# A change to a kernel

A Trainium2 kernel in raw Bass. Each change is traced through the code before it is run; then its result is given, and at the end why.

## The inputs

From the reference program:

~~~python
kernel_name = 'mk_flamingo_gated_d1_seqx_r4_db9ae3'
~~~

The reference program's inputs, by name, type and shape:

~~~text
x: float32 [16, 256, 256]
ctx_1024: float32 [16, 77, 256]
fside_Bx16xSxS2_0: float32 [16, 16, 256, 77]
fside_SxS2_0: float32 [256, 77]
mask_BxS2_bf0: bool [16, 77]
g_xattn: float32 [1]
g_ffn: float32 [1]
L0_xattn_Wq: float32 [256, 256]
L0_xattn_bq: float32 [256]
L0_xattn_Wk: float32 [256, 256]
L0_xattn_bk: float32 [256]
L0_xattn_Wv: float32 [256, 256]
L0_xattn_bv: float32 [256]
L0_xattn_Wo: float32 [256, 256]
L0_xattn_bo: float32 [256]
L0_ffn_shared_up: float32 [2, 128, 256]
L0_ffn_shared_down: float32 [2, 256, 128]
L0_ffn_routed_up: float32 [16, 128, 256]
L0_ffn_routed_down: float32 [16, 256, 128]
L0_ffn_router_w: float32 [16, 256]
~~~

## The kernel

This version passes the check below. Parts that the changes do not touch are left out, as marked.

~~~python
from contextlib import ExitStack
import concourse.bass as bass
from concourse import mybir
F32 = mybir.dt.float32
FR = mybir.dt.float32r
U8 = mybir.dt.uint8
U32 = mybir.dt.uint32
ALU = mybir.AluOpType
ACT = mybir.ActivationFunctionType
X = mybir.AxisListType.X
B, T, E = 16, 256, 256
H, D, S = 16, 16, 77
N_SHARED, N_ROUTED, TOP_K, HID = 2, 16, 4, 128
NE = N_SHARED + N_ROUTED
LN_EPS = 1e-5
SCALE = D ** -0.5
# ... lines 17 to 21 left out
C = E // P
HPC = H // C
QH = 4
QN = H // QH
QW = QH * S
HS = H * S
NCH = -(-HS // P)
HSP = NCH * P
SPLIT = -(-HPC * S // P)
FIRST2 = HPC * S // P
NSLOT = SPLIT + NCH - FIRST2
HB = 3
LAG = 2
CTX = B * S
# ... lines 36 to 61 stand in the diff
K_UNITS = [(m, sum(KW[:i]), KW[i]) for i in range(len(KW)) for m in range(C)]
V_UNITS = B // 2
V_PIECES = []
for _h in range(H):
    _r = _h * S
    while _r < (_h + 1) * S:
        _k = _r // P
        _n = min((_h + 1) * S, (_k + 1) * P) - _r
        _slot = _k if _h < HPC else SPLIT + _k - FIRST2
        V_PIECES.append((_h, _r - _h * S, _n, _slot, _r % P))
# ... lines 72 to 80 stand in the diff
    KV_ORDER += [("V", i) for i in V_AT if V_AT[i] == _pos]
def full_kv(what, i):
    return KV_ORDER.index((what, i)) + 1
def block_program(nc, x, ctxT, mask, attn_mask, g_x, g_f, wkvT, wqoT, bqk, bo, bv, wffn, wr, ident_c, pick_c, iota_c,
                  out):
    with ExitStack() as es:
        def sb(name, shape, dt=F32):
            return es.enter_context(nc.sbuf_tensor(name, shape, dt))
        def sem(name):
            return es.enter_context(nc.semaphore(name))
        def f32(ap):
            return ap.bitcast(F32)
        k_scr = nc.dram_tensor("k_scr", [2, C, P, CTX], F32, kind="Internal").ap()
        v_scr = nc.dram_tensor("v_scr", [V_UNITS, S, 2, 2 * E], F32, kind="Internal").ap()
        x1_scr = nc.dram_tensor("x1_scr", [G, P, TILES * E], F32, kind="Internal").ap()
        w_ffn = sb("w_ffn", [P, 2, NE, 4 * P], FR)
        w_qo = sb("w_qo", [P, 2, 2, C * E], FR)
        w_rt = sb("w_rt", [P, 2, C * N_ROUTED], FR)
        pick = sb("pick", [P, N_ROUTED, P], FR)
        k_blk = sb("k_blk", [P, 2, C, HPC * S], FR)
        v_blk = sb("v_blk", [P, 2, NSLOT, P], FR)
        p_t = sb("p_t", [P, 2, NCH, 2 * P], FR)
        scr = sb("scr", [P, 2, HSP])
# ... lines 104 to 109 left out
        xn = sb("xn", [P, TILES, E])
        x_in = sb("x_in", [P, TILES, E])
        x_res = sb("x_res", [P, TILES, E])
        x_out = sb("x_out", [P, TILES, E])
# ... lines 114 to 116 left out
        am = sb("am", [P, 2, S])
        mask_u = sb("mask_u", [P, BPG * S], U8)
        mask_f = sb("mask_f", [P, BPG, S])
        am_b = sb("am_b", [P, BPG, 2, S])
        b_qk = sb("b_qk", [P, 2 * C])
        bo_b = sb("bo_b", [P, E])
        bv_b = sb("bv_b", [P, E])
# ... lines 124 to 132 left out
        mx = sb("mx", [P, 2, H])
        den = sb("den", [P, 2, H])
        rden = sb("rden", [P, 2, H])
# ... lines 136 to 146 left out
        ctx_raw = scr[:, :, 0:CTX]
        late = 13
        ctx_t = [w_ffn[:, l, late:, :].rearrange("p k n -> p (k n)")[:, 0:C * CTX].rearrange("p (c n) -> p c n", c=C)
                 for l in (HI, LO)]
        v_st = w_ffn[:, :, late - 2:late, :]
# ... lines 152 to 156 left out
        lg_t = scr[0:N_ROUTED, 1, 0:TOK]
        ffn_t = scr[:, 0, 0:C * TOK].rearrange("p (c n) -> p c n", c=C)
        w_stage = [gel[:, :, :].rearrange("p a n -> p (a n)"), x_out[:, :, :].rearrange("p a n -> p (a n)")]
        banks = [es.enter_context(nc.psum_tensor(f"bank{k}", [P, 512], F32)) for k in range(NBANK)]
# ... lines 161 to 164 left out
        bank_full = [sem(f"bank_full{k}") for k in range(NBANK)]
        bank_free = [sem(f"bank_free{k}") for k in range(NBANK)]
        bias_in, am_in = sem("bias_in"), sem("am_in")
        ident_in, consts_in, ctx_in, kv_in, qo_in, small_in = (sem(s) for s in (
            "ident_in", "consts_in", "ctx_in", "kv_in", "qo_in", "small_in"))
        ctx_rest_in, ctx_rest_lo, kv_full, kv_free = (sem(s) for s in (
            "ctx_rest_in", "ctx_rest_lo", "kv_full", "kv_free"))
        ctx_hi, ctx_lo, kv_hi, kv_lo, qo_hi, qo_lo = (sem(s) for s in (
            "ctx_hi", "ctx_lo", "kv_hi", "kv_lo", "qo_hi", "qo_lo"))
        k_hi, v_hi, v_lo = (sem(s) for s in ("k_hi", "v_hi", "v_lo"))
        k_stored = sem("k_stored")
        v_stored = [sem("v_stored0"), sem("v_stored1")]
        w_in = [sem("w_in0"), sem("w_in1")]
        w_hi, w_lo, zeroed, picked, tan_done, tbo_done = (sem(s) for s in (
            "w_hi", "w_lo", "zeroed", "picked", "tan_done", "tbo_done"))
        x_loaded, mask_loaded, mask_neg, mask_ready = (sem(s) for s in (
            "x_loaded", "mask_loaded", "mask_neg", "mask_ready"))
        ln_stats, ln_aggr, ln_var, ln_rstd, xn_ready, xr_ready = (sem(s) for s in (
# ... lines 183 to 188 stand in the diff
        x2_hi, x2_lo = sem("x2_hi"), sem("x2_lo")
        up_full, up_read, gate_full, gated, h_hi, h_lo, down_done = (sem(s) for s in (
            "up_full", "up_read", "gate_full", "gated", "h_hi", "h_lo", "down_done"))
        ffn_read, fout_full, fout_added = sem("ffn_read"), sem("fout_full"), sem("fout_added")
        xo_loaded, x1_stored, out_stored = sem("xo_loaded"), sem("x1_stored"), sem("out_stored")
        x_v = x.rearrange("(g t p) e -> g p t e", t=TILES, p=P)
        out_v = out.rearrange("(g t p) e -> g p t e", t=TILES, p=P)
        x1_v = x1_scr.rearrange("g p (t e) -> g p t e", t=TILES)
# ... lines 197 to 204 left out
            return isinstance(g, int) and g < 0
        def kv_bank(what, i):
            return kv_ps[(full_kv(what, i) - 1) % len(kv_ps)]
        block = es.enter_context(nc.Block())
        @block.sync
        def _(sp):
            def load_blocks_k(b):
                for h8 in range(HPC):
# ... lines 213 to 224 stand in the diff
                for h8 in range(HPC):
                    sp.dma_start(f32(k_blk[D * h8:D * h8 + D, :, :, S * h8:S * h8 + S]).rearrange("p l c s -> p (l c) s"),
                                 f32(k_st[D * h8:D * h8 + D, :, :, 0:S]).rearrange("p l c s -> p (l c) s"))\
                        .then_inc(kblk_loaded, 16)
                store_k(0)
                sp.wait_ge(v_lo, 1)
                for h, s0, n, slot, p0 in V_PIECES:
                    c0 = D * (h % HPC)
                    sp.dma_start(f32(v_blk[p0:p0 + n, :, slot, c0:c0 + D]),
                                 f32(v_st[s0:s0 + n, :, 0, D * h:D * h + D])).then_inc(vblk_loaded, 16)
                store_v(0)
            def store_k(i):
                off, w = sum(KW[:i]), KW[i]
# ... lines 238 to 240 left out
            def store_v(i):
                sp.wait_ge(v_lo, i + 1)
                sp.dma_start(v_scr[i], f32(v_st[0:S, :, i % 2, :])).then_inc(v_stored[i % 2], 16)
# ... lines 244 to 252 left out
            sp.dma_start(mask_u[:, :], mask_v[0:1, :].to_broadcast([P, BPG * S])).then_inc(mask_loaded, 16)
# ... lines 254 to 260 left out
            def body(g, n, ffn=True, ahead=True):
                for pos in HALVES:
                    if before_all(g):
                        for i in K_AT:
                            if pos == K_AT[i]:
                                store_k(i)
                        for i in V_AT:
                            if pos == V_AT[i]:
                                store_v(i)
                    if pos == AT["S1"] + 0.5:
                        u = ("S1", QN - 1)
                        sp.wait_ge(zeroed, 5)
                        sp.wait_ge(bank_full[BANK[u]], full_count(u, n))
                        if before_all(g):
                            sp.wait_ge(k_stored, 16)
                        load_blocks_k(2 * n + 1)
                        if ffn:
                            sp.wait_ge(x1_stored, 16 * g + 16)
                            sp.wait_ge(zeroed, 5)
                            sp.wait_ge(out_stored, 16 * g + 16)
# ... lines 281 to 292 stand in the diff
                        sp.wait_ge(bank_full[BANK[u]], full_count(u, n))
                        load_blocks_k(2 * n + 2)
                    if pos == AT["PV1"] and ahead:
                        sp.wait_ge(zeroed, 5)
                        sp.wait_ge(xr_ready, n + 1)
                        sp.wait_ge(zeroed, 5)
                        sp.wait_ge(xn_ready, 8 * n + 4)
                        sp.dma_start(x_in[:, :, :], x_v[bass.ds(n + 1, 1)].rearrange("o p t e -> (o p) t e"))\
                            .then_inc(x_loaded, 16)
                        sp.wait_ge(zeroed, 5)
# ... lines 303 to 315 stand in the diff
                        sp.dma_start(x1_v[bass.ds(n, 1)].rearrange("o p t e -> (o p) t e"), x_res[:, :, :])\
                            .then_inc(x1_stored, 16)
                if ffn:
                    store_rows(g)
            def store_rows(g):
                sp.wait_ge(zeroed, 5)
                sp.wait_ge(fout_added, 2 * g + 4)
                sp.dma_start(out_v[bass.ds(g, 1)].rearrange("o p t e -> (o p) t e"), x_out[:, :, :])\
                    .then_inc(out_stored, 16)
            body(-1, 0, ffn=False)
# ... lines 326 to 337 left out
        def _(act):
# ... lines 339 to 343 left out
            def keys_hi(j):
                for i, (m, off, w) in enumerate(K_UNITS[C * j:C * j + C], C * j):
                    act.wait_ge(kv_full, full_kv("K", i))
                    if m == 0 and j == 1:
                        act.wait_ge(kblk_loaded, 16 * HPC)
# ... lines 349 to 352 left out
            def values_hi(i):
                act.wait_ge(kv_free, full_kv("V", i))
                if i == 2:
                    act.wait_ge(vblk_loaded, 16 * len(V_PIECES))
                if i >= 2:
                    act.wait_ge(v_stored[i % 2], 16 * (i // 2))
                nc.scalar.activation(v_st[0:S, HI, i % 2, :], v_f[0:S, i % 2, :], ACT.Copy).then_inc(v_hi, 1)
# ... lines 360 to 376 left out
            def take_xt(u, n):
                act.wait_ge(bank_full[BANK[u]], full_count(u, n))
                nc.scalar.activation(xo_t[:, HI, u[1], :], bank(u)[:, :], ACT.Copy).then_inc(xt_hi, 1)
            def take_q(u, n):
                act.wait_ge(bank_full[BANK[u]], full_count(u, n))
                nc.scalar.activation(q_t[:, HI, u[1], :], bank(u)[:, :], ACT.Identity,
                                     bias=b_qk[:, u[1]:u[1] + 1]).then_inc(q_hi, 1)
            def exps(t, n):
                act.wait_ge(shifted, 4 * n + t + 1)
                nc.scalar.activation(scr[:, t % 2, 0:HS], scr[:, t % 2, 0:HS], ACT.Exp).then_inc(exp_done, 1)
            def take_pt(u, n):
                t, i = int(u[0][2]), u[1]
                k = min(4, NCH - 4 * i)
                act.wait_ge(bank_full[BANK[u]], full_count(u, n))
# ... lines 391 to 393 left out
            def take_o(u, n):
                j = int(u[0][2])
                act.wait_ge(bank_full[BANK[u]], full_count(u, n))
                nc.scalar.activation(xo_t[:, HI, :, T * j:T * j + T], bank(u)[:, :].rearrange("p (c n) -> p c n", c=C),
                                     ACT.Copy).then_inc(ot_hi, 1)
            def take_logits(u, n):
                act.wait_ge(bank_full[BANK[u]], full_count(u, n))
                nc.scalar.activation(lg_t, bank(u)[0:N_ROUTED, :], ACT.Copy).then_inc(bank_free[BANK[u]], 1)
            def router_exp(n):
                act.wait_ge(bank_free[BANK[("RT", 0)]], full_count(("RT", 0), n))
                nc.scalar.activation(r_exp[:, :, :], r_exp[:, :, :], ACT.Exp).then_inc(r_exped, 1)
            def take_gates(u, n):
                act.wait_ge(bank_full[BANK[u]], full_count(u, n))
                nc.scalar.activation(gate_t[0:2 * N_ROUTED, :], bank(u)[0:2 * N_ROUTED, :], ACT.Copy)\
                    .then_inc(bank_free[BANK[u]], 1)
            def take(u, n):
                if u[0] in ("XT", "X2"):
                    take_xt(u, n)
                elif u[0] == "Q":
                    take_q(u, n)
                elif u[0][:2] == "PT":
                    take_pt(u, n)
                elif u[0][:2] == "PV":
                    take_o(u, n)
                elif u[0] == "R":
                    take_logits(u, n)
# ... lines 420 to 426 stand in the diff
                        exps(t, n)
                if pos == AT["GATE"]:
                    router_exp(n)
                if pos == AT["HAND"]:
                    hand_over(n)
            def next_attention(pos, n):
                for u in units_at(pos, AHEAD):
                    take(u, n)
            def hand_over(n):
                if before_all(n - 1):
                    act.wait_ge(k_stored, 16 * len(KW))
                else:
                    act.wait_ge(up_full, NE * n)
                act.wait_ge(xt_hi, 4 * n + 4)
                nc.scalar.activation(x2_t[:, HI, :, :], f32(xo_t[:, HI, :, :]), ACT.Copy).then_inc(x2_hi, 1)
            def gelu(e, g):
                act.wait_ge(up_full, NE * g + e + 1)
                act.wait_ge(h_lo, NE * g + e + 1)
                nc.scalar.activation(gel[:, e % 2, :], up_ps[e % 2][:, :], ACT.Gelu).then_inc(up_read, 1)
            def hidden_hi(e, g):
                if e % NE < N_SHARED:
                    act.wait_ge(up_read, NE * g + e + 3)
                else:
                    act.wait_ge(gated, N_ROUTED * g + e - N_SHARED + 2)
                act.wait_ge(down_done, NE * g + e + 1)
                nc.scalar.activation(hid[:, e % HB, HI, :], gel[:, e % 2, :], ACT.Copy).then_inc(h_hi, 1)
            def take_ffn(g):
                act.wait_ge(down_done, NE * g + NE + HB)
                for m in range(C):
                    nc.scalar.activation(ffn_t[:, m, :], dn_ps[m][:, :], ACT.Copy, scale=g_tan[:, 1:2])\
# ... lines 457 to 469 stand in the diff
                            next_attention(pos, n + 1)
                        if before_all(g):
                            context_and_weights(pos)
            def context_and_weights(pos):
                for j in K_AT:
                    if pos == K_AT[j]:
                        keys_hi(j)
                for i in V_AT:
                    if pos == V_AT[i]:
                        values_hi(i)
                for p in W_AT:
                    if pos == W_AT[p]:
# ... lines 482 to 488 left out
            for pos in HALVES:
                next_attention(pos, 0)
                if pos == AHEAD["XT"]:
# ... lines 492 to 498 left out
            body(-1, 0, ffn=False)
# ... lines 500 to 502 left out
            body(G - 1, G, attend=False, ahead=False)
        @block.vector
        def _(dve):
            nc.vector.memset(neg_half[:, :], -0.5).then_inc(zeroed, 1)
            nc.vector.memset(f32(k_blk[:, :, :, :]), 0.0).then_inc(zeroed, 1)
            nc.vector.memset(f32(v_blk[:, :, :, :]), 0.0).then_inc(zeroed, 1)
            nc.vector.memset(scr[:, :, HS:HSP], 0.0).then_inc(zeroed, 1)
            nc.vector.memset(f32(gate_t[:, :]), 0.0).then_inc(zeroed, 1)
# ... lines 511 to 518 left out
            def keys_lo(j):
                for i, (m, off, w) in enumerate(K_UNITS[C * j:C * j + C], C * j):
# ... lines 521 to 524 left out
            def values(i):
# ... lines 526 to 528 left out
                nc.vector.tensor_tensor(v_f[0:S, i % 2, :].rearrange("p (j n) -> p j n", j=2),
                                        kv_bank("V", i)[0:S, :].rearrange("p (j n) -> p j n", j=2),
                                        bc_mid(bv_b[0:S, :], 2), ALU.add).then_inc(kv_free, 1)
# ... lines 532 to 554 left out
            def take_xt(u, n):
                dve.wait_ge(xt_hi, 4 * n + (2 if u[0] == "X2" else 0) + u[1] + 1)
                nc.vector.tensor_tensor(xo_t[:, LO, u[1], :], bank(u)[:, :], f32(xo_t[:, HI, u[1], :]),
                                        ALU.subtract).then_inc(bank_free[BANK[u]], 1)
            def take_q(u, n):
                m = u[1]
                dve.wait_ge(q_hi, 2 * n + m + 1)
                nc.vector.scalar_tensor_tensor(out=q_t[:, LO, m, :], in0=bank(u)[:, :], scalar=b_qk[:, m:m + 1],
                                               in1=f32(q_t[:, HI, m, :]), op0=ALU.add, op1=ALU.subtract)\
                    .then_inc(bank_free[BANK[u]], 1)
            def take_scores(u, n):
                t, i = int(u[0][1]), u[1]
                s = scr[:, t % 2, 0:HS].rearrange("p (h s) -> p h s", h=H)
                if t == 0 and i == 0:
                    dve.wait_ge(mask_ready, 2 * n + 2)
                dve.wait_ge(bank_full[BANK[u]], full_count(u, n))
                nc.vector.scalar_tensor_tensor(out=s[:, QH * i:QH * i + QH, :],
# ... lines 572 to 583 stand in the diff
                s = scr[:, t % 2, 0:HS].rearrange("p (h s) -> p h s", h=H)
                dve.wait_ge(exp_done, 4 * n + t + 1)
                nc.vector.tensor_reduce(den[:, t % 2, :], s, X, ALU.add).then_inc(sum_done, 1)
                dve.wait_ge(sum_done, 4 * n + t + 1)
                nc.vector.reciprocal(rden[:, t % 2, :], den[:, t % 2, :]).then_inc(rden_done, 1)
            def take_pt(u, n):
                t, i = int(u[0][2]), u[1]
                k = min(4, NCH - 4 * i)
                dve.wait_ge(pt_hi, 12 * n + 3 * t + i + 1)
                nc.vector.tensor_tensor(p_t[:, LO, 4 * i:4 * i + k, P * (t % 2):P * (t % 2) + P],
                                        bank(u)[:, 0:k * P].rearrange("p (k n) -> p k n", k=k),
                                        f32(p_t[:, HI, 4 * i:4 * i + k, P * (t % 2):P * (t % 2) + P]),
                                        ALU.subtract).then_inc(bank_free[BANK[u]], 1)
            def take_o(u, n):
                j = int(u[0][2])
                dve.wait_ge(ot_hi, 2 * n + j + 1)
                nc.vector.tensor_tensor(xo_t[:, LO, :, T * j:T * j + T],
                                        bank(u)[:, :].rearrange("p (c n) -> p c n", c=C),
                                        f32(xo_t[:, HI, :, T * j:T * j + T]), ALU.subtract)\
                    .then_inc(bank_free[BANK[u]], 1)
            def residual(u, n):
                i = u[1]
                dve.wait_ge(xr_ready, n + 1)
                dve.wait_ge(bank_full[BANK[u]], full_count(u, n))
                nc.vector.scalar_tensor_tensor(out=x_res[:, 2 * i:2 * i + 2, :],
                                               in0=bank(u)[:, :].rearrange("p (t n) -> p t n", t=2),
                                               scalar=g_tan[:, 0:1], in1=x_res[:, 2 * i:2 * i + 2, :],
                                               op0=ALU.mult, op1=ALU.add).then_inc(bank_free[BANK[u]], 1)
            def shift_logits(n):
                u = ("RT", 0)
                lg = bank(u)[:, :].rearrange("p (t n) -> p t n", t=TILES)[:, :, 0:N_ROUTED]
                base = ROUTER_STEPS * n
                dve.wait_ge(bank_full[BANK[u]], full_count(u, n))
                nc.vector.tensor_reduce(r_max[:, :], lg, X, ALU.max).then_inc(router, 1)
                dve.wait_ge(router, base + 1)
                nc.vector.tensor_tensor(r_exp[:, :, :], lg, bc_last(r_max[:, :], N_ROUTED), ALU.subtract)\
                    .then_inc(bank_free[BANK[u]], 1)
            def gates(n):
                base = ROUTER_STEPS * n
                dve.wait_ge(r_exped, n + 1)
                nc.vector.tensor_reduce(r_sum[:, :], r_exp[:, :, :], X, ALU.add).then_inc(router, 1)
# ... lines 625 to 645 left out
                nc.vector.tensor_reduce(r_sel[:, :, :], r_eq[:, :, :, :], X, ALU.max).then_inc(router, 1)
# ... lines 647 to 654 left out
            def take(u, n):
                if u[0] in ("XT", "X2"):
                    take_xt(u, n)
                elif u[0] == "Q":
                    take_q(u, n)
                elif u[0][:2] == "PT":
                    take_pt(u, n)
                elif u[0][:2] == "PV":
                    take_o(u, n)
                elif u[0][0] == "S":
                    take_scores(u, n)
# ... lines 666 to 678 stand in the diff
                    layer_norm(x_res, n, 1)
                if pos == AT["GATE"]:
                    shift_logits(n)
                if pos == AT["PICK"]:
                    gates(n)
                if pos == AT["HAND"]:
                    hand_over(n)
            def next_attention(pos, n):
                if pos == AHEAD["LN1"]:
                    dve.wait_ge(x_loaded, 16 * n + 16)
                    layer_norm(x_in, n, 0)
                    if before_all(n - 1):
                        dve.wait_ge(am_in, 16)
                    additive_mask(n)
                for u in units_at(pos, AHEAD):
                    take(u, n)
            def hand_over(n):
                if before_all(n - 1):
                    dve.wait_ge(k_stored, 16 * len(KW))
                else:
                    dve.wait_ge(up_full, NE * n)
                for c in range(C):
                    dve.wait_ge(bank_free[BANK[("X2", c)]], full_count(("X2", c), n))
                nc.vector.tensor_copy(x2_t[:, LO, :, :], f32(xo_t[:, LO, :, :])).then_inc(x2_lo, 1)
            def gate(e, g):
                if e >= N_SHARED:
                    dve.wait_ge(up_read, NE * g + e + 3)
                    dve.wait_ge(gate_full, N_ROUTED * g + e - N_SHARED + 1)
                    nc.vector.tensor_tensor(gel[:, e % 2, :], gel[:, e % 2, :], gt_ps[:, :], ALU.mult)\
                        .then_inc(gated, 1)
            def add_ffn(g):
                dve.wait_ge(xo_loaded, 16 * g + 16)
                for i in range(2):
                    dve.wait_ge(fout_full, 2 * g + i + 1)
# ... lines 713 to 715 left out
            def body(g, n, ffn=True, attend=True, ahead=True):
                for e in SLOTS:
                    for pos in (e, e + 0.5):
                        if attend:
# ... lines 720 to 724 left out
                        if pos == e and ffn and e < NE:
                            gate(e, g)
                if ffn:
                    add_ffn(g)
            def context(pos):
                for j in K_AT:
                    if pos == K_AT[j]:
                        keys_lo(j)
                for i in V_AT:
                    if pos == V_AT[i]:
# ... lines 735 to 738 left out
            for pos in HALVES:
# ... lines 740 to 743 left out
            body(-1, 0, ffn=False)
# ... lines 745 to 747 left out
            body(G - 1, G, attend=False, ahead=False)
        @block.gpsimd
        def _(pool):
# ... lines 751 to 761 left out
            def values_lo(i):
                pool.wait_ge(v_hi, i + 1)
                if i == 2:
                    pool.wait_ge(vblk_loaded, 16 * len(V_PIECES))
                if i >= 2:
                    pool.wait_ge(v_stored[i % 2], 16 * (i // 2))
                nc.gpsimd.tensor_tensor(v_st[0:S, LO, i % 2, :], v_f[0:S, i % 2, :], f32(v_st[0:S, HI, i % 2, :]),
# ... lines 769 to 772 left out
            def rows(n):
# ... lines 774 to 781 left out
            def probabilities(t, n):
                s = scr[:, t % 2, 0:HS].rearrange("p (h s) -> p h s", h=H)
                pool.wait_ge(rden_done, 4 * n + t + 1)
                nc.gpsimd.tensor_tensor(s, s, bc_last(rden[:, t % 2, :], S), ALU.mult).then_inc(p_ready, 1)
            def attention(pos, n):
                if pos == (max(V_AT.values()) + 0.5 if before_all(n - 1) else SLOTS[0]):
                    rows(n)
                for t in range(TILES):
                    if pos == AT[f"N{t}"]:
                        probabilities(t, n)
                if pos == AT["LN2"]:
                    root(n, 1)
            def next_attention(pos, n):
                if pos == AHEAD["LN1"]:
                    root(n, 0)
            def hidden_lo(e, g):
                pool.wait_ge(h_hi, NE * g + e + 1)
                nc.gpsimd.tensor_tensor(hid[:, e % HB, LO, :], gel[:, e % 2, :], f32(hid[:, e % HB, HI, :]),
# ... lines 800 to 808 stand in the diff
                            next_attention(pos, n + 1)
                        if before_all(g):
                            context_and_weights(pos)
            def context_and_weights(pos):
                for i in V_AT:
                    if pos == V_AT[i]:
                        values_lo(i)
                for p in W_AT:
                    if pos == W_AT[p]:
                        split_w(p)
                if pos == AT["X2"]:
                    pool.wait_ge(consts_in, 32)
                    nc.gpsimd.tensor_copy(pick[:, :, :], bc_last(pick_f[:, :], P)).then_inc(picked, 1)
            pool.wait_ge(zeroed, 1)
            values_lo(0)
            for pos in HALVES:
# ... lines 825 to 837 left out
            body(-1, 0, ffn=False)
# ... lines 839 to 841 left out
            body(G - 1, G, attend=False, ahead=False)
        @block.tensor
        def _(pe):
            def product(dst, pairs, first=True, last=True):
                k = 0
                for lhs, rhs in pairs:
                    for a, b in PASSES:
                        mm = nc.tensor.matmul(dst, lhs(a), rhs(b), start=first and k == 0,
                                              stop=last and k == 3 * len(pairs) - 1)
                        k += 1
                return mm
            def w_half(w, which, c, m0, m1):
                return lambda l: w[:, l, which, c * E + m0:c * E + m1]
            def keys(j):
                if j > 0:
                    pe.wait_ge(ctx_rest_lo, 1)
                for i, (m, off, w) in enumerate(K_UNITS[C * j:C * j + C], C * j):
# ... lines 859 to 861 left out
                            [(w_half(w_kv, 0, c, m * P, m * P + P),
                              lambda l, c=c: ctx_t[l][:, c, off:off + w]) for c in range(C)]).then_inc(kv_full, 1)
            def values(i):
                if full_kv("V", i) > len(kv_ps):
                    pe.wait_ge(kv_free, full_kv("V", i) - len(kv_ps))
                for j in range(2):
                    b = 2 * i + j
                    mm = product(kv_bank("V", i)[0:S, j * E:(j + 1) * E],
                                 [(lambda l, c=c: ctx_t[l][:, c, b * S:(b + 1) * S],
                                   w_half(w_kv, 1, c, 0, E)) for c in range(C)])
                mm.then_inc(kv_full, 1)
            def refill(u, n):
                pe.wait_ge(bank_free[BANK[u]], full_count(u, n) - 1)
            def read(u, n):
                pe.wait_ge(bank_free[BANK[u]], full_count(u, n))
            def transpose_rows(u, n):
                pe.wait_ge(xn_ready, 8 * n + (8 if u[0] == "X2" else 4))
                refill(u, n)
                for t in range(TILES):
                    mm = nc.tensor.transpose(bank(u)[:, t * P:(t + 1) * P], xn[:, t, u[1] * P:(u[1] + 1) * P],
                                             ident[:, :])
                mm.then_inc(bank_full[BANK[u]], 1)
            def queries(u, n):
                m = u[1]
                read(("XT", 0), n)
                read(("XT", 1), n)
                refill(u, n)
                product(bank(u)[:, :], [(w_half(w_qo, 0, c, m * P, m * P + P),
                                         lambda l, c=c: xo_t[:, l, c, :]) for c in range(C)])\
                    .then_inc(bank_full[BANK[u]], 1)
            def scores(u, n):
                t, i = int(u[0][1]), u[1]
                if i == 0:
                    pe.wait_ge(kblk_loaded, (2 * n + t // 2 + 1) * (HPC * 16))
                    if t == 0:
                        read(("Q", 0), n)
                        read(("Q", 1), n)
                c, o = i // (QN // C), QW * (i % (QN // C))
                refill(u, n)
                product(bank(u)[:, 0:QW], [(lambda l: q_t[:, l, c, t * P:(t + 1) * P],
                                            lambda l: k_blk[:, l, c, o:o + QW])]).then_inc(bank_full[BANK[u]], 1)
            def transpose_p(u, n):
                t, i = int(u[0][2]), u[1]
                if i == 0:
                    pe.wait_ge(p_ready, 4 * n + t + 1)
                refill(u, n)
                for k in range(4 * i, min(4 * i + 4, NCH)):
                    mm = nc.tensor.transpose(bank(u)[:, (k - 4 * i) * P:(k - 4 * i + 1) * P],
                                             scr[:, t % 2, k * P:(k + 1) * P], ident[:, :])
                mm.then_inc(bank_full[BANK[u]], 1)
            def head_outputs(u, n):
                j = int(u[0][2])
                pe.wait_ge(vblk_loaded, (2 * n + j + 1) * (len(V_PIECES) * 16))
                for i in range(3):
# ... lines 916 to 922 stand in the diff
            def project(u, n):
                read(("PV0", 0), n)
                read(("PV1", 0), n)
                refill(u, n)
                for t in (2 * u[1], 2 * u[1] + 1):
                    mm = product(bank(u)[:, (t % 2) * E:(t % 2 + 1) * E],
                                 [(lambda l, c=c, t=t: xo_t[:, l, c, t * P:(t + 1) * P],
                                   w_half(w_qo, 1, c, 0, E)) for c in range(C)])
                mm.then_inc(bank_full[BANK[u]], 1)
            def logits(n):
                read(("X2", 0), n)
                read(("X2", 1), n)
                u = ("R", 0)
                if before_all(n - 1):
                    pe.wait_ge(qo_lo, 2)
                refill(u, n)
                product(bank(u)[0:N_ROUTED, :],
                        [(lambda l, c=c: w_rt[:, l, c * N_ROUTED:(c + 1) * N_ROUTED],
                          lambda l, c=c: xo_t[:, l, c, :]) for c in range(C)]).then_inc(bank_full[BANK[u]], 1)
            def logits_rows(n):
                u = ("RT", 0)
                read(("R", 0), n)
                refill(u, n)
                for t in range(TILES):
                    mm = nc.tensor.transpose(bank(u)[:, t * P:(t + 1) * P], scr[:, 1, t * P:(t + 1) * P], ident[:, :])
                mm.then_inc(bank_full[BANK[u]], 1)
            def gate_columns(n):
                u = ("GT", 0)
                pe.wait_ge(router, ROUTER_STEPS * n + ROUTER_STEPS)
                refill(u, n)
                for t in range(TILES):
                    mm = nc.tensor.transpose(bank(u)[0:2 * N_ROUTED, t * P:(t + 1) * P], gate2[:, t, :], ident[:, :])
                mm.then_inc(bank_full[BANK[u]], 1)
            def fill(u, n):
                if u[0] in ("XT", "X2"):
                    transpose_rows(u, n)
                elif u[0] == "Q":
                    queries(u, n)
                elif u[0][0] == "S":
                    scores(u, n)
                elif u[0][:2] == "PT":
                    transpose_p(u, n)
                elif u[0][:2] == "PV":
                    head_outputs(u, n)
                elif u[0] == "O":
                    project(u, n)
                elif u[0] == "R":
                    logits(n)
                elif u[0] == "RT":
                    logits_rows(n)
                elif u[0] == "GT":
                    gate_columns(n)
            def up(e, g):
                if e == NE:
# ... lines 977 to 980 left out
                pe.wait_ge(up_read, NE * g + e + 1)
                w = e % NE
# ... lines 983 to 985 left out
            def spread_gate(e, g):
                r = e - N_SHARED
                if r == 0:
                    pe.wait_ge(picked, 1)
                    pe.wait_ge(bank_free[BANK[("GT", 0)]], full_count(("GT", 0), g))
# ... lines 991 to 993 left out
            def down(e, g):
                if e == 0:
                    pe.wait_ge(fout_added, 2 * g + 2)
                pe.wait_ge(h_lo, NE * g + e + 3)
                for m in range(C):
                    mm = product(dn_ps[m][:, :], [(lambda l: w_ffn[:, l, e, 2 * P + m * P:2 * P + (m + 1) * P],
                                                   lambda l: hid[:, e % HB, l, :])],
                                 first=e == 0, last=e == NE - 1)
                mm.then_inc(down_done, 1)
            def ffn_rows(g):
                pe.wait_ge(ffn_read, 2 * g + 2)
                for i in range(2):
                    for t in (2 * i, 2 * i + 1):
                        for m in range(C):
                            mm = nc.tensor.transpose(dn_ps[i][:, (t % 2) * E + m * P:(t % 2) * E + (m + 1) * P],
                                                     ffn_t[:, m, t * P:(t + 1) * P], ident[:, :])
                    mm.then_inc(fout_full, 1)
            def body(g, n, ffn=True, attend=True, ahead=True):
                for e in SLOTS:
                    if ffn and e == SLOTS[-1]:
                        down(e - LAG, g)
                    if (ffn and e < NE) or (attend and e >= NE):
                        up(e, g)
                    for pos in (e, e + 0.5):
                        if pos > e and ffn and e < SLOTS[-1]:
                            if e < NE:
# ... lines 1020 to 1025 stand in the diff
                            for u in units_at(pos, AHEAD):
                                fill(u, n + 1)
                        if before_all(g):
                            context(pos)
                if ffn:
                    ffn_rows(g)
            def context(pos):
                for j in K_AT:
                    if pos == K_AT[j]:
                        keys(j)
                for i in V_AT:
                    if pos == V_AT[i]:
# ... lines 1038 to 1043 left out
            for pos in HALVES:
                if pos == AHEAD["Q"]:
                    pe.wait_ge(qo_lo, 1)
                for u in units_at(pos, AHEAD):
                    fill(u, 0)
            body(-1, 0, ffn=False)
# ... lines 1050 to 1052 left out
            body(G - 1, G, attend=False, ahead=False)
def kernel(x, ctx_1024, fside_Bx16xSxS2_0, fside_SxS2_0, mask_BxS2_bf0, g_xattn, g_ffn, L0_xattn_Wq, L0_xattn_bq,
# ... lines 1055 to 1066 left out
    up_t = ups.reshape(NE, HID, C, P).transpose(3, 0, 2, 1)
    down_t = downs.transpose(2, 0, 1).reshape(HID, NE, C, P)
    arrays = {
        "x": np.asarray(x).reshape(B * T, E),
        "ctxT": np.asarray(ctx_1024).reshape(CTX, E).T.reshape(C, P, CTX).transpose(1, 0, 2),
# ... lines 1072 to 1078 left out
        "bo": np.asarray(L0_xattn_bo).reshape(1, E),
        "bv": np.asarray(L0_xattn_bv).reshape(1, E),
        "wffn": np.concatenate([up_t.reshape(P, NE, C * P), down_t.reshape(P, NE, C * P)], axis=2).reshape(P, -1),
# ... lines 1082 to 1091 left out
    out = nc.dram_tensor("out_rows", (B * T, E), F32, kind="ExternalOutput").ap()
    block_program(nc, *args, out)
    r = run_bass_kernel_spmd(nc, [arrays], core_ids=[0])
    return r.results[0]["out_rows"].reshape(B, T, E)
~~~

## The check

Each version is built for the chip and then run in the instruction-level simulator with its race detector on. The run must end, and the outputs must be finite and agree with the reference within bounds. A version can fail by a data race, a semaphore race, a deadlock, NaN or inf, wrong values, a read of memory that it has not written, or a refusal by the build. The simulator fills memory that was never written with NaN and refuses most reads of bytes that still belong to an earlier tile. The race detector takes semaphore waits and drains, with what follows from them, as order. Queue order serves between TensorE's matmuls and transposes, except in the row-tile case below; on another engine it does not order a compute instruction's write after an earlier compute instruction's read, whatever the distance. It also counts as data races, when nothing orders them, two engines on one PSUM bank and 32-partition quadrant, reads included; two matmuls from different row tiles of one tiling mode into one bank and quadrant; and two Pool instructions in which different Q7 cores both read or both write the same 16 partitions, the cores being counted from each operand's start partition. A wait on an engine's compute instruction covers its earlier compute instructions. Most reads of SBUF or PSUM bytes last written under another tensor's name are refused, padding included.

## Change 1, to the kernel above

~~~diff
--- before.py
+++ after.py
@@ -36,26 +36,38 @@
 HI, LO = 0, 1
 PASSES = ((HI, HI), (HI, LO), (LO, HI))
 SLOTS = range(LAG, NE + LAG)
-AT = {"S0": 2, "M0": 2.5, "E0": 3, "S1": 3, "N0": 3.5, "M1": 3.5, "E1": 4, "N1": 4.5, "PT0": 4.5, "S2": 5.5, "PT1": 6,
-      "M2": 6, "E2": 6.5, "N2": 7, "PV0": 7, "S3": 7, "M3": 7.5, "E3": 8, "PT2": 8, "N3": 8.5, "PT3": 9.5, "PV1": 11,
-      "O": 12, "LN2": 12, "X2": 14, "R": 15, "RT": 15.5, "GATE": 15.5, "PICK": 16, "HAND": 17, "GT": 18}
-AHEAD = {"LN1": 16.5, "XT": 18, "Q": 19}
+AT = {"S0": 2, "M0": 2.5, "SH0": 3, "E0": 3.5, "N0": 4, "PT0": 5,
+      "S1": 4, "M1": 4.5, "SH1": 5, "E1": 5.5, "N1": 6, "PT1": 7, "PV0": 8,
+      "S2": 6, "M2": 6.5, "SH2": 7, "E2": 7.5, "N2": 8, "PT2": 9,
+      "S3": 8, "M3": 8.5, "SH3": 9, "E3": 9.5, "N3": 10, "PT3": 11, "PV1": 12,
+      "O": 13.5, "LN2": 14, "X2": 15, "R": 16, "RT": 16.5, "GATE": 16.5, "PICK": 17, "HAND": 17, "GT": 19}
+AHEAD = {"LN1": 16, "XT": 18, "Q": 18.5}
 NBANK = 3
 N_UNITS = {"XT": 2, "Q": 2, "S0": QN, "S1": QN, "PT0": 3, "S2": QN, "PT1": 3, "PV0": 1, "S3": QN, "PT2": 3, "PT3": 3,
            "PV1": 1, "O": 2, "X2": 2, "R": 1, "RT": 1, "GT": 1}
-def units_at(pos, table):
+PER_HALF = {"S": 2, "PT": 2, "O": 1, "Q": 1}
+def units_at(pos, table, taken=False):
     out = []
     for step in N_UNITS:
         if step in table:
-            in_pairs = step[0] == "S" or step[:2] == "PT"
-            out += [(step, i) for i in range(N_UNITS[step])
-                    if table[step] + (0.5 * (i // 2) if in_pairs else 0) == pos]
+            per = PER_HALF.get(step.rstrip("0123"), N_UNITS[step])
+            late = 0.5 if taken and step[:2] == "PV" else 0
+            out += [(step, i) for i in range(N_UNITS[step]) if table[step] + late + 0.5 * (i // per) == pos]
     return out
 HALVES = [e + h for e in SLOTS for h in (0, 0.5)]
-UNITS = [u for table in (AHEAD, AT) for pos in HALVES for u in units_at(pos, table)]
-BANK = {u: i % NBANK for i, u in enumerate(UNITS)}
-USE = {u: i // NBANK for i, u in enumerate(UNITS)}
-USES = [sum(1 for u in UNITS if BANK[u] == k) for k in range(NBANK)]
+def place_units():
+    bank_of, use_of, used, last, held = {}, {}, [0] * NBANK, list(range(NBANK)), {}
+    for table in (AHEAD, AT):
+        for pos in HALVES:
+            for u in units_at(pos, table):
+                k = min((b for b in range(NBANK) if held.get(b, 0) < pos), key=lambda b: last[b])
+                bank_of[u], use_of[u] = k, used[k]
+                used[k] += 1
+                last[k] = NBANK + sum(used)
+                if u[0][:2] == "PV":
+                    held[k] = pos + 0.5
+    return bank_of, use_of, used
+BANK, USE, USES = place_units()
 def full_count(u, n):
     return n * USES[BANK[u]] + (USE[u] + 1)
 KW = [412, 410, 410]
@@ -72,9 +84,9 @@
         _r += _n
 WP = NE // 2
 ROUTER_STEPS = 18
-K_AT = {1: 3, 2: 4}
-V_AT = {1: 5, 2: 5.5, 3: 6.5, 4: 8.5, 5: 9, 6: 10, 7: 10.5}
-W_AT = {0: 3.5, 1: 5, 2: 7, 3: 9, 4: 11, 5: 12.5, 6: 13.5, 7: 14.5, 8: 16}
+K_AT = {1: 3, 2: 5}
+V_AT = {1: 3.5, 2: 5.5, 3: 6.5, 4: 7.5, 5: 9, 6: 9.5, 7: 10.5}
+W_AT = {0: 3.5, 1: 4.5, 2: 6, 3: 7.5, 4: 8.5, 5: 11, 6: 12, 7: 13, 8: 14}
 KV_ORDER = [("K", 0), ("K", 1), ("V", 0)]
 for _pos in HALVES:
     KV_ORDER += [("K", C * j + m) for j in K_AT if K_AT[j] == _pos for m in range(C)]
@@ -183,6 +195,7 @@
             "ln_stats", "ln_aggr", "ln_var", "ln_rstd", "xn_ready", "xr_ready"))
         xt_hi, q_hi, pt_hi, ot_hi = (sem(s) for s in ("xt_hi", "q_hi", "pt_hi", "ot_hi"))
         kblk_loaded, vblk_loaded = sem("kblk_loaded"), sem("vblk_loaded")
+        heads_half = sem("heads_half")
         max_done, shifted, exp_done, sum_done, rden_done, p_ready = (sem(s) for s in (
             "max_done", "shifted", "exp_done", "sum_done", "rden_done", "p_ready"))
         router, r_exped = sem("router"), sem("r_exped")
@@ -213,12 +226,17 @@
                     sp.dma_start(f32(k_blk[D * h8:D * h8 + D, :, :, S * h8:S * h8 + S]).rearrange("p l c s -> p (l c) s"),
                                  k_scr[:, :, D * h8:D * h8 + D, bass.ds(b * S, S)].rearrange("l c p s -> p (l c) s"))\
                         .then_inc(kblk_loaded, 16)
-            def load_blocks_v(i, j):
+            def load_blocks_v(i, j, before, u, n):
+                sp.wait_ge(zeroed, 5)
+                sp.wait_ge(heads_half, before)
                 v_b = v_scr[bass.ds(i, 1)].rearrange("o s l e -> (o s) l e")
-                for h, s0, n, slot, p0 in V_PIECES:
+                for h, s0, rows, slot, p0 in V_PIECES:
                     c0 = D * (h % HPC)
-                    sp.dma_start(f32(v_blk[p0:p0 + n, :, slot, c0:c0 + D]),
-                                 v_b[s0:s0 + n, :, j * E + D * h:j * E + D * h + D]).then_inc(vblk_loaded, 16)
+                    if h == HPC and s0 == 0:
+                        sp.wait_ge(zeroed, 5)
+                        sp.wait_ge(bank_full[BANK[u]], full_count(u, n))
+                    sp.dma_start(f32(v_blk[p0:p0 + rows, :, slot, c0:c0 + D]),
+                                 v_b[s0:s0 + rows, :, j * E + D * h:j * E + D * h + D]).then_inc(vblk_loaded, 16)
             def first_blocks():
                 sp.wait_ge(zeroed, 5)
                 sp.wait_ge(kv_free, 2)
@@ -281,12 +299,9 @@
                             sp.dma_start(x_out[:, :, :], x1_v[bass.ds(g, 1)].rearrange("o p t e -> (o p) t e"))\
                                 .then_inc(xo_loaded, 16)
                     if pos == AT["PV0"]:
-                        u = ("PV0", 0)
-                        sp.wait_ge(zeroed, 5)
-                        sp.wait_ge(bank_full[BANK[u]], full_count(u, n))
                         if before_all(g):
                             sp.wait_ge(v_stored[0], 16)
-                        load_blocks_v(n, 1)
+                        load_blocks_v(n, 1, 2 * n + 1, ("PV0", 0), n)
                     if pos == AT["S3"] + 0.5 and ahead:
                         u = ("S3", QN - 1)
                         sp.wait_ge(zeroed, 5)
@@ -303,13 +318,10 @@
                         sp.wait_ge(mask_neg, n + 1)
                         sp.dma_start(mask_u[:, :], mask_v[bass.ds(n + 1, 1), :].to_broadcast([P, BPG * S]))\
                             .then_inc(mask_loaded, 16)
-                        u = ("PV1", 0)
-                        sp.wait_ge(zeroed, 5)
-                        sp.wait_ge(bank_full[BANK[u]], full_count(u, n))
                         if before_all(g):
                             sp.wait_ge(v_stored[1], 16)
-                        load_blocks_v(n + 1, 0)
-                    if pos == AT["O"]:
+                        load_blocks_v(n + 1, 0, 2 * n + 2, ("PV1", 0), n)
+                    if pos == AT["O"] + 0.5:
                         u = ("O", 1)
                         sp.wait_ge(zeroed, 5)
                         sp.wait_ge(bank_free[BANK[u]], full_count(u, n))
@@ -420,7 +432,7 @@
                 elif u[0] == "GT":
                     take_gates(u, n)
             def attention(pos, n):
-                for u in units_at(pos, AT):
+                for u in units_at(pos, AT, taken=True):
                     take(u, n)
                 for t in range(TILES):
                     if pos == AT[f"E{t}"]:
@@ -457,13 +469,13 @@
                         .then_inc(ffn_read, 1)
             def body(g, n, ffn=True, attend=True, ahead=True):
                 for e in SLOTS:
-                    if (ffn and e <= NE) or (attend and e > NE):
-                        hidden_hi(e - 1, g)
                     if ffn and e == SLOTS[-1]:
                         take_ffn(g)
                     if (ffn and e < NE) or (attend and e >= NE):
                         gelu(e, g)
                     for pos in (e, e + 0.5):
+                        if pos > e and ((ffn and e <= NE) or (attend and e > NE)):
+                            hidden_hi(e - 1, g)
                         if attend:
                             attention(pos, n)
                         if ahead:
@@ -572,12 +584,14 @@
                                                in0=bank(u)[:, 0:QW].rearrange("p (h s) -> p h s", h=QH),
                                                scalar=SCALE, in1=bc_mid(am_b[:, t // 2, t % 2, :], QH),
                                                op0=ALU.mult, op1=ALU.add).then_inc(bank_free[BANK[u]], 1)
-            def shift(t, n):
+            def maximum(t, n):
                 s = scr[:, t % 2, 0:HS].rearrange("p (h s) -> p h s", h=H)
                 for i in range(QN):
                     u = (f"S{t}", i)
                     dve.wait_ge(bank_free[BANK[u]], full_count(u, n))
                 nc.vector.tensor_reduce(mx[:, t % 2, :], s, X, ALU.max).then_inc(max_done, 1)
+            def shift(t, n):
+                s = scr[:, t % 2, 0:HS].rearrange("p (h s) -> p h s", h=H)
                 dve.wait_ge(max_done, 4 * n + t + 1)
                 nc.vector.tensor_tensor(s, s, bc_last(mx[:, t % 2, :], S), ALU.subtract).then_inc(shifted, 1)
             def normal(t, n):
@@ -666,13 +680,15 @@
                 elif u[0] == "O":
                     residual(u, n)
             def attention(pos, n):
-                for u in units_at(pos, AT):
+                for u in units_at(pos, AT, taken=True):
                     take(u, n)
                 for t in range(TILES):
+                    if pos == AT[f"SH{t}"]:
+                        shift(t, n)
                     if pos == AT[f"N{t}"]:
                         normal(t, n)
                     if pos == AT[f"M{t}"]:
-                        shift(t, n)
+                        maximum(t, n)
                 if pos == AT["LN2"]:
                     for i in range(2):
                         dve.wait_ge(bank_free[BANK[("O", i)]], full_count(("O", i), n))
@@ -800,9 +816,9 @@
                                         ALU.subtract).then_inc(h_lo, 1)
             def body(g, n, ffn=True, attend=True, ahead=True):
                 for e in SLOTS:
-                    if (ffn and e <= NE) or (attend and e > NE):
-                        hidden_lo(e - 1, g)
                     for pos in (e, e + 0.5):
+                        if pos > e and ((ffn and e <= NE) or (attend and e > NE)):
+                            hidden_lo(e - 1, g)
                         if attend:
                             attention(pos, n)
                         if ahead:
@@ -916,7 +932,9 @@
                     read((f"PT{2 * j + 1}", i), n)
                 refill(u, n)
                 product(bank(u)[:, 0:T], [(lambda l, k=k: v_blk[:, l, k, :], lambda l, k=k: p_t[:, l, k, :])
-                                          for k in range(SPLIT)])
+                                          for k in range(SPLIT)]).then_inc(heads_half, 1)
+            def head_outputs_2(j):
+                u = (f"PV{j}", 0)
                 product(bank(u)[:, T:2 * T], [(lambda l, k=k: v_blk[:, l, SPLIT + k - FIRST2, :],
                                                lambda l, k=k: p_t[:, l, k, :]) for k in range(FIRST2, NCH)])\
                     .then_inc(bank_full[BANK[u]], 1)
@@ -1020,6 +1038,9 @@
                                 spread_gate(e, g)
                             down(e - LAG, g)
                         if attend:
+                            for j in range(2):
+                                if pos == AT[f"PV{j}"] + 0.5:
+                                    head_outputs_2(j)
                             for u in units_at(pos, AT):
                                 fill(u, n)
                         if ahead:
~~~

### Trace

1. The diff, hunk by hunk.
   - `AT`/`AHEAD`: new positions. `GT` moves 18 to 19, `XT` stays at 18, `Q` moves 19 to 18.5. `shift` is split by the new keys `SH0` to `SH3`.
   - `PER_HALF`, `units_at(..., taken)`: O and Q now go one unit per half slot. PV is taken half a slot late.
   - `place_units` replaces the round robin for `BANK`, `USE`, `USES` on 3 banks, with a hold on PV's bank.
   - `K_AT`, `V_AT`, `W_AT`: set-up positions.
   - `heads_half`: new semaphore. `load_blocks_v` is gated by it and, from head 8, by `bank_full`.
   - sync body: two PV waits move into `load_blocks_v`, and the x1 store moves to `O` + 0.5.
   - ACT and Pool: `hidden_hi` and `hidden_lo` move to the half position. PV is taken late.
   - DVE: `maximum` and `shift` are separated.
   - PE: `head_outputs` is split, with `head_outputs_2` half a slot later.

2. `heads_half` against `v_blk`. HPC*S = 616, so SPLIT = 5 and FIRST2 = 4. Heads 0 to 7 use slots 0 to 4 and heads 8 to 15 start at slot 5. The first product reads `range(SPLIT)`, then does `.then_inc(heads_half, 1)`. After PV0 of n=0 the value is 1 and after PV1 it is 2. The loads wait for `2 * n + 1` and `2 * n + 2`, which are 1 and 2. At `h == HPC and s0 == 0` the queue also waits on PV's `bank_full`, which follows the second product. Both halves of the buffer are covered, and each wait names a definite value.

3. Does anything enter PV's bank between its two products? PV0 is filled at 8 and `held[k] = 8.5`. The filter `held.get(b, 0) < pos` excludes that bank at 8 and at 8.5, and 9 is the first position allowed. `head_outputs_2` runs at 8.5 before the fills. Its opening matmul clears the bank's has_written bits, but by the Trainium skill's PSUM page only bits are cleared, not data. The columns 0:T are already complete, so no partial sum is lost. ACT and DVE take PV at 8.5 only after `bank_full`, so no bank is read during a write.

4. `p_t` reuse. PT2 is filled at 9, after the second product in PE order. ACT writes `p_t` for PT2 only after its `bank_full`. The TensorE page says matmuls complete in program order, so this write follows the read by PV0. PT3 at 11 is ordered the same way.

5. `scr` reuse. PT0 reads `scr` slot 0 at 5 and 5.5, and S2 refills that slot from 6 behind its own `bank_full`. PT1 at 7 and 7.5 precedes S3 at 8. `maximum` retains the `bank_free` waits on all four S units, and `shift` retains the `max_done` wait. Both counts still reach 4n+t+1.

6. Moved hidden stages. `gelu(e, g)` asks `h_lo` for NE*g+e+1, while `down(e)` asks for NE*g+e+3 for hidden e. So gelu(e) depends on hidden e-2, issued one slot earlier. At e=19, `take_ffn` needs down(17), which needs hidden 17, issued at 18.5. No cycle arises here.

7. Now the unit order. `full_count(u, n)` is `n * USES[BANK[u]] + (USE[u] + 1)`. It numbers a bank's uses as AHEAD units of n, then AT units of n, then AHEAD units of n+1. PE must fill in that order on each bank, because `refill` waits for `bank_free` at `full_count(u, n) - 1`. In the old table GT was at 18 and AT fills go before AHEAD fills at one position, so GT preceded XT. Does the new table keep this?

8. Placement of AHEAD, starting with `last = [0, 1, 2]`. At 18, XT0 gets bank 0 and `last[0]` = 4. XT1 gets bank 1 and `last[1]` = 5. At 18.5, Q0 gets bank 2 with `last[2]` = 6. At 19, Q1 gets bank 0. Thus the first use of bank 0 is XT0, of bank 1 XT1, and of bank 2 Q0. GT, at 19, is the last unit of the AT table and has the last use of whichever bank it gets, so `USE` = USES - 1 there.

9. PE in `body(-1, 0, ffn=False)`, where attend and ahead are both true. At 18 it fills XT0 and XT1 of n=1, then at 18.5 Q0 of n=1, and at 19 GT of n=0. The waits are:
   - XT0 of n=1: `bank_free[0]` at USES[0].
   - XT1 of n=1: `bank_free[1]` at USES[1].
   - Q0 of n=1: `bank_free[2]` at USES[2].

   Each value requires every n=0 use of that bank to be released. If GT is on bank 0 or 1, PE stops at 18; if on bank 2, at 18.5.

10. Can another increment supply the missing count? Every unit has one release: DVE for XT, X2, Q, S, PT, PV, O and RT, and ACT for R and GT. GT's is in `take_gates`, which first waits for GT's `bank_full`. That increment comes from `gate_columns`, behind the blocked instruction in PE's own program. `router_exp` increments only `r_exped`. The cycle is therefore closed: the ahead unit waits for GT's release, and GT's fill stands behind that unit.

11. Could the prologue escape this? It fills only AHEAD units of n=0, whose first waits are for 0. The block first occurs in the first body, whichever bank GT has.

12. Remaining places. O1 is filled at 14 and LN2 at 14 waits on both O banks. The store at `O` + 0.5 waits on `bank_free` of O1. `hand_over` at 17 is after X2 at 15. The inside of `layer_norm` and some set-up waits are left out, so LN1 at 16 against X2's reads of `xn` cannot be decided here. No printed line before position 18 shows an unordered access.

13. Weighing: the split PV work and the hidden-stage moves close on their waits. GT at 19 behind XT at 18 and Q0 at 18.5 contradicts the use numbering on all three possible banks, independently of timing. The forecast is a standstill in the first body, with PE waiting on a `bank_free` that only a later PE fill can bring about. A race in an omitted line is the smaller alternative.

Verdict before the run: it deadlocks (chance of passing: 3 in 100).

### Result

The version deadlocked.

~~~text
DeadlockException: Deadlock detected!
simulate(): machine quiescent with 33 timeline(s) still parked — deadlock:
  core 0 I-1719: parked on SemWait { wait: SyncWait { sync_type: semaphore, id: 149, ant_name: Some("q_hi"), wait_mode: sem_ge_imm, wait_value: Some(3), wait_reg: None }, receive_overhead_ns: 7 }
  core 0 I-2553: parked on SemWait { wait: SyncWait { sync_type: semaphore, id: 169, ant_name: Some("h_hi"), wait_mode: sem_ge_imm, wait_value: Some(1), wait_reg: None }, receive_overhead_ns: 35 }
  core 0 I-3228: parked on SemWait { wait: SyncWait { sync_type: semaphore, id: 105, ant_name: Some("bank_free2"), wait_mode: sem_ge_imm, wait_value: Some(14), wait_reg: None }, receive_overhead_ns: 29 }
[cut]
~~~

## Trying a fix

Steps 7 to 9 found this fault. The wait on `bank_free2` for 14 is the `refill` of Q0 for n=1: `GT` is the fourteenth use of bank 2 and PE fills it later, at 19. The `q_hi` wait for 3 is DVE's `take_q` behind it. The message is cut.

~~~diff
--- before.py
+++ after.py
@@ -41,5 +41,5 @@
       "S2": 6, "M2": 6.5, "SH2": 7, "E2": 7.5, "N2": 8, "PT2": 9,
       "S3": 8, "M3": 8.5, "SH3": 9, "E3": 9.5, "N3": 10, "PT3": 11, "PV1": 12,
-      "O": 13.5, "LN2": 14, "X2": 15, "R": 16, "RT": 16.5, "GATE": 16.5, "PICK": 17, "HAND": 17, "GT": 19}
+      "O": 13.5, "LN2": 14, "X2": 15, "R": 16, "RT": 16.5, "GATE": 16.5, "PICK": 17, "HAND": 17, "GT": 18}
 AHEAD = {"LN1": 16, "XT": 18, "Q": 18.5}
 NBANK = 3
~~~

At 18 PE fills the units of `AT` before those of `AHEAD`, so `GT` precedes XT0, XT1 and Q0, as its use number demands. Its input comes from `PICK` at 17 and ACT takes it at 18. The last `spread_gate`, at 17.5, reads `gate_t` before that. No bank assignment or total changes. The remaining risk is a second fault behind the standstill, chiefly in left-out lines around `W_AT` and the staging buffers, which the earlier set-up positions touch. Chance of passing: 77 in 100.

The patched version passed the check.

The run confirms that `"GT": 18` ends the standstill and that no second fault was behind it; the patched version was not run on a chip. It cures the fault and gives up only the later position of GT. In the forecast, "as its use number demands" holds for Q0 on bank 2 alone: XT0 and XT1 are on banks 0 and 1. That `spread_gate` reads `gate_t` rests on left-out lines.

## Why change 1 failed

The rule is in the code: `full_count` numbers a bank's uses as `AHEAD` units of n, `AT` units of n, then `AHEAD` units of n+1, and PE has to fill each bank in that order. Before the change GT and XT shared position 18, where PE fills `AT` units first. A chip would hang too, since the wait is unsatisfiable; the Trainium skill's page on debugging hangs lists that cause. On a chip: not run.

The trace in hindsight. Step 9 decided it, with steps 7, 8 and 10. It left GT's bank open and covered all three; the placement over the 41 units makes it bank 2, with `USES` = 14, 13, 14, so the branch "if on bank 2, at 18.5" is the one that occurred.

Step 12 rested on left-out lines for LN1 at 16 against the reads of `xn`. The patched version keeps `"LN1": 16`, so the check accepts that placement there. The failing run had gone past LN1 of n=1 before it stopped at 18.5, but PE and DVE reached no later body, so by itself it does not settle the placement. The trace named no second fault, and the patched version showed none.

To carry over. When a schedule table is edited in a kernel whose wait values number a bank's uses table by table, check that the queue which fills the bank meets the last unit of round n before the first ahead unit of round n+1 on that bank, ties within one position included.
